# A change to a kernel

A Trainium2 kernel in raw Bass. Each change is traced through the code before it is run; then its result is given, and at the end why.

## The inputs

From the reference program:

~~~python
kernel_name = 'mk_conv_seq_d2_conv_nhwc256_r4_bc2a24'
~~~

The reference program's inputs, by name, type and shape:

~~~text
x: float32 [32, 56, 56, 64]
L0_conv_W: float32 [3, 3, 64, 64]
L0_conv_b: float32 [64]
L1_conv_ln1_g: float32 [64]
L1_conv_ln1_b: float32 [64]
L1_conv_wqkv: float32 [64, 192]
L1_conv_bqkv: float32 [192]
L1_conv_wo: float32 [64, 64]
L1_conv_bo: float32 [64]
L1_conv_ln2_g: float32 [64]
L1_conv_ln2_b: float32 [64]
L1_conv_w1: float32 [64, 256]
L1_conv_bm1: float32 [256]
L1_conv_w2: float32 [256, 64]
L1_conv_bm2: float32 [64]
~~~

## The kernel

This version passes the check below. Parts that the changes do not touch are left out, as marked.

~~~python
from contextlib import ExitStack
import concourse.bass as bass
from concourse import mybir
from concourse.alu_op_type import AluOpType as ALU
ACT = mybir.ActivationFunctionType
AX = mybir.AxisListType
F32 = mybir.dt.float32
F32R = mybir.dt.float32r
BF16 = mybir.dt.bfloat16
U32 = mybir.dt.uint32
C = 64
IMG = 56
NW = 7
WS = IMG // NW
R = NW * NW
RT = WS * WS
ST = NW * RT
NT = R * RT
HEADS = 8
HD = C // HEADS
TOPK = 4
PADW = IMG + 2
RND = 12582912.0
LEVELS = 7.0
EPS = 1e-5
HG = 4
NG = HEADS // HG
NP3 = 3 * HG * HD
VC = 18
VW = 4 * VC
STEPS = 2 * R
RING = NW
ST_LAG = 3
PV_LAG = 4
AHEAD = 2
LEAD = 18
END = STEPS + LEAD
P_AT, P_EVERY = 18, 6
F_AT, F_EVERY = 60, 7
X_AT, X_EVERY = 62, 5
ROUTE_AT = 62
A_LOAD, B_LOAD = 70, 6
QK_DMAS, V_DMAS = 3, 4
KV_DMAS = 5
def p_item(h):
    return [(k, h - P_AT - P_EVERY * k) for k in range(NW) if 0 <= h - P_AT - P_EVERY * k <= 10]
def f_item(h):
    return [(s, h - F_AT - F_EVERY * s) for s in range(NW) if 0 <= h - F_AT - F_EVERY * s <= 13]
def x_item(h):
    return [(k, h - X_AT - X_EVERY * k) for k in range(NW) if 0 <= h - X_AT - X_EVERY * k <= 3]
def live(m, kind):
    return m >= 0 if kind == "lead" else m < STEPS if kind == "last" else True
def place(m):
    return m % STEPS // R, m % R
def group_end(m):
    return m % NW % 2 == 1 or m % NW == NW - 1
def groups(m):
    return m // NW * 4 + m % NW // 2
def build(nc, io):
    x, out = io["x"], io["out"]
    PAIRS = x.shape[0]
    with ExitStack() as ctx:
        def sb(name, shape, dt=F32):
            return ctx.enter_context(nc.sbuf_tensor(name, shape, dt))
        def sem(name):
            return ctx.enter_context(nc.semaphore(name))
        def dram(name, shape):
            return nc.dram_tensor(name, shape, F32, kind="Internal").ap()
        qk_d = dram("qk_d", (PAIRS, 2, 2 * C, 3, NT))
        v_d = dram("v_d", (PAIRS, 2, RT, R, VW))
        xi_d = dram("xi_d", (PAIRS, NW, 2 * C, ST))
        max_d = dram("max_d", (RING, HEADS // 2, 128))
        ident = sb("ident", [128, 128])
        pick = sb("pick", [128, 128])
# ... lines 75 to 91 left out
        xin = sb("xin", [128, ST])
        xi = sb("xi", [128, ST], F32R)
        sq = sb("sq", [128, ST])
        rs = sb("rs", [128, ST])
        xh = sb("xh", [128, ST])
        stg = sb("stg", [128, 2, 2, ST], F32R)
        vstg = sb("vstg", [128, 4, 2, VW])
        rx = sb("rx", [128, R])
        reg = sb("reg", [C, 2, 2, R])
        lg = sb("lg", [R, 2, R])
        top = sb("top", [R, 2, 8])
        topi = sb("topi", [R, 2, 8], U32)
        idx = [sb(f"idx{i}", [1, R * TOPK], U32) for i in range(2)]
        ks = [sb(f"ks{i}", [128, NG, R, RT], F32R) for i in range(2)]
        vs = [sb(f"vs{i}", [128, R, VW]) for i in range(2)]
        qm = [sb(f"qm{i}", [128, NW, NG, HG, RT], F32R) for i in range(2)]
        kg = [sb(f"kg{i}", [128, NG, TOPK, RT], F32R) for i in range(RING)]
        vg = [sb(f"vg{i}", [128, 2 * VW + 16]) for i in range(RING)]
        mx = [sb(f"mx{i}", [128, 32]) for i in range(2)]
        tr = [sb(f"tr{i}", [128, 32]) for i in range(2)]
        pt = [sb(f"pt{i}", [128, 2, 512]) for i in range(2)]
        um0 = sb("um0", [128, NW, ST])
        um1 = sb("um1", [128, 2, ST])
        rc = sb("rc", [128, 2, ST])
        xf = sb("xf", [128, 2, ST])
        x2 = sb("x2", [128, 2, ST])
        st2 = sb("st2", [128, ST])
        nm2 = sb("nm2", [128, ST])
        hid = sb("hid", [128, 4, ST])
        ot = sb("ot", [128, 2, ST])
        raw = um0[:].rearrange("p s t -> p (s t)")
        wqk_raw, wv_raw, w1_raw, wo_raw = raw[:, 0:128], raw[:, 128:192], raw[:, 192:448], raw[:, 448:576]
        wconv_f, wpos, wneg = (raw[:, 576 + 576 * i:1152 + 576 * i].rearrange("p (m b) -> p m b", b=C) for i in range(3))
        ps = ctx.enter_context(nc.psum_tensor("ps", [128, 8, 512], F32))
        names = """w_loaded zeroed const_ready diag_ready wabs sign_ready zero2 small_full small_ready folded
            xq_done xq_ready conv_full xi_ready center_full sq_ready var_full lnv_ready rs_ready xh_ready rx_ready
            qk_full h_ready l_ready v_full v_ready xi_stored qk_staged v_staged
            reg_full reg_ready logit_full lg_ready top_ready topi_ready
            kd_ready kp_ready vg_ready sm_full mx_ready tr_ready st_full pt_ready u_full u_ready um_ready
            sum_full lns_ready rcs_ready un_ready y_full x2_ready xc2_full sq2_ready var2_full lnv2_ready rs2_ready
            nm2_ready h_full z_ready hid_ready o_full ot_ready waited x_loaded x_abs""".split()
        S = {n: sem(n) for n in names}
        q_loaded = [sem(f"q_loaded{i}") for i in range(2)]
        kv_loaded = [sem(f"kv_loaded{i}") for i in range(2)]
        idx_loaded = [sem(f"idx_loaded{i}") for i in range(2)]
        hopped = [sem(f"hopped{i}") for i in range(2)]
        row_ready = [sem(f"row_ready{i}") for i in range(RING)]
        xf_loaded = [sem(f"xf_loaded{i}") for i in range(2)]
        out_stored = [sem(f"out_stored{i}") for i in range(2)]
        tables = []
        block = ctx.enter_context(nc.Block())
        def merged(m, u):
            i, r = place(m)
            t0 = (m % NW - u + 1) * RT
            strip = um0[:, r // NW] if i == 0 else um1[:, r // NW % 2]
            return strip[:, t0:t0 + u * RT].rearrange("p (u t) -> p u t", u=u)
        def settled(eng):
            eng.sem_inc(S["waited"], 1)
        def load_table(act):
            act.add_instruction(mybir.InstLoadActFuncSet(name=f"I-{4000000 + len(tables)}", act_func_set_id=6, engine=mybir.EngineType.Activation, ins=[], outs=[]))
            tables.append(1)
        def stored_before(s):
            return s // 2
        def per_pair(b):
            return len(range(b, NW, 2))
        def gather_ready(eng, p, m):
            i, r = place(m)
            if r == 0:
                pair = p + m // STEPS
                eng.wait_ge(kv_loaded[i], (pair + 1) * (16 * KV_DMAS))
                settled(eng)
                eng.wait_ge(idx_loaded[i], (pair + 1) * 16)
                settled(eng)
        def regions(eng, regs, m, first, n):
            i, r = place(m)
            eng.load(regs[0:n], idx[i][0:1, r * TOPK + first:r * TOPK + first + n])
            return [eng.snap(t, min_val=0, max_val=R - 1) for t in regs[0:n]]
        def gathered(eng, p, m):
            for name in ("kd_ready", "kp_ready", "vg_ready"):
                eng.wait_ge(S[name], p * STEPS + m)
                settled(eng)
        def queries(eng, q, c, heads):
            i, s = c // NW, c % NW
            src = qk_d[bass.ds(q, 1), i, 0:C, :, ST * s:ST * s + ST].rearrange("o (g h d) q (s t) -> g h (o d q) s t", g=NG, h=HG, s=NW)
            for g, h in heads:
                eng.dma_start(qm[c % 2][24 * h:24 * h + 24, :, g, h, :].bitcast(F32), src[g, h]).then_inc(q_loaded[c % 2], 16)
        def keys_values(eng, q, i, n):
            if n < 3:
                src = qk_d[bass.ds(q, 1), i, C:2 * C, n // 2, :].rearrange("o (g c) n -> (o c) g n", g=NG)
                dst = ks[i][n:NP3:3].rearrange("p g r t -> p g (r t)").bitcast(F32)
            else:
                src = v_d[bass.ds(q, 1), i].rearrange("o t r n -> (o t) (r n)")
                dst = vs[i][64 * (n - 3):64 * (n - 3) + 64].rearrange("p r n -> p (r n)")
            eng.dma_start(dst, src).then_inc(kv_loaded[i], 16)
        def loads(eng, p, h, kind):
            t, c = h % NW, h // NW
            if t in (3, 4, 5) and live((c + 1) * NW, kind):
                if t == 3 and not (kind == "lead" and c < 1):
                    eng.wait_ge(S["st_full"], (p * STEPS + c * NW) * 2)
                    settled(eng)
                queries(eng, p + (c + 1) // 14, (c + 1) % 14, [(g, h) for g in range(NG) for h in range(HG)][(t - 3) * 3:(t - 2) * 3])
            if kind == "loop":
                if h == A_LOAD:
                    staged_all(eng, p + 1)
                    gathered(eng, p, R)
                if 0 <= h - A_LOAD < 2 * KV_DMAS and (h - A_LOAD) % 2 == 0:
                    keys_values(eng, p + 1, 0, (h - A_LOAD) // 2)
            local = h if kind == "lead" else h - STEPS
            if local >= 0 and kind != "last":
                if local == B_LOAD and kind != "lead":
                    gathered(eng, p, STEPS)
                if 0 <= local - B_LOAD < 2 * KV_DMAS and (local - B_LOAD) % 2 == 0:
                    keys_values(eng, p if kind == "lead" else p + 1, 1, (local - B_LOAD) // 2)
        def first_loads(eng):
            staged_all(eng, 0)
            queries(eng, 0, 0, [(g, h) for g in range(NG) for h in range(HG)])
            for n in range(KV_DMAS):
                keys_values(eng, 0, 0, n)
        def staged_all(eng, q):
            eng.wait_ge(S["qk_staged"], (q + 1) * (16 * QK_DMAS * NW))
            settled(eng)
            eng.wait_ge(S["v_staged"], (q + 1) * (16 * V_DMAS * NW))
            settled(eng)
        def steps(eng, step, before):
            before()
            for h in range(LEAD):
                step(0, h, "lead")
            with eng.Fori(0, PAIRS - 1) as p:
                for h in range(LEAD, END):
                    step(p, h, "loop")
            for h in range(LEAD, END):
                step(PAIRS - 1, h, "last")
        @block.sync
        def _(sp):
            n = [0]
            def load(dst, src):
                sp.dma_start(dst, src).then_inc(S["w_loaded"], 16)
                n[0] += 1
            def col(i, src, rows=2):
                for h in range(rows):
                    load(cols[64 * h:64 * h + 64, i:i + 1], src.rearrange("(p o) -> p o", o=1))
            def load_x(q, k):
                sp.wait_ge(S["xq_done"], 1 + q * NW + k)
                settled(sp)
                sp.dma_start(xin[:], x[bass.ds(q, 1), :, ST * k:ST * k + ST].rearrange("o p n -> (o p) n")).then_inc(S["x_loaded"], 16)
            def stage(q, h):
                for k, off in p_item(h):
                    cut = slice(ST * k, ST * k + ST)
                    if off == 2:
                        sp.wait_ge(S["xi_ready"], q * NW + k + 1)
                        settled(sp)
                        sp.dma_start(xi_d[bass.ds(q, 1), k].rearrange("o p n -> (o p) n"), xi[:].bitcast(F32)).then_inc(S["xi_stored"], 16)
                    def part(slot, rows, low):
                        dst = qk_d[bass.ds(q, 1), :, 0:rows, slot, cut].rearrange("o i c n -> (o c) i n")
                        sp.dma_start(dst, stg[0:rows, low].bitcast(F32)).then_inc(S["qk_staged"], 16)
                    def value(i, half):
                        dst = v_d[bass.ds(q, 1), i, :, NW * k + half:NW * k + NW:2].rearrange("o t r n -> (o t) r n")
                        sp.dma_start(dst, vstg[64 * half:64 * half + 64, 0:4 - half, i, :]).then_inc(S["v_staged"], 16)
                    if off == 7:
                        sp.wait_ge(S["l_ready"], q * (2 * NW) + 2 * k + 2)
                        settled(sp)
                        part(0, 2 * C, 0)
                        part(1, 2 * C, 1)
                    if off == 8:
                        part(2, C, 0)
                        sp.wait_ge(S["v_ready"], q * NW + k + 1)
                        settled(sp)
                        value(0, 0)
                    if off == 9:
                        value(0, 1)
                        value(1, 0)
                    if off == 10:
                        value(1, 1)
            def route(q, i):
                sp.wait_ge(S["topi_ready"], q + 1)
                settled(sp)
                sp.dma_start(idx[i][0:1, :].rearrange("o (y k) -> o y k", k=TOPK), topi[:, i, 0:TOPK]).then_inc(idx_loaded[i], 16)
            def step(p, h, kind):
                T = p * STEPS + h
                t, c = h % NW, h // NW
                m = h - 1
                if live(m, kind):
                    sp.wait_ge(hopped[m % 2], (p * R + m // 2 + 1) * 16)
                    settled(sp)
                    sp.dma_start(qm[m // NW % 2][NP3:NP3 + 1, m % NW].rearrange("o g h t -> o (g h t)").bitcast(F32),
                                 max_d[m % RING].rearrange("j p -> (j p)").unsqueeze(0)).then_inc(row_ready[m % RING], 16)
                if live(h, kind):
                    sp.wait_ge(S["tr_ready"], T + 1)
                    settled(sp)
                    sp.dma_start(max_d[h % RING].rearrange("j (b n) -> b j n", n=32), tr[h % 2][0:128:8, :]).then_inc(hopped[h % 2], 16)
                if kind == "loop":
                    stage(p + 1, h)
                    if h == A_LOAD - 2:
                        gathered(sp, p, R)
                        route(p + 1, 0)
                    for k, off in x_item(h):
                        if off == 0:
                            next_x(p, k)
                local = h if kind == "lead" else h - STEPS
                if local >= 0 and kind != "last":
                    q = p if kind == "lead" else p + 1
                    if local == B_LOAD - 2:
                        if kind != "lead":
                            gathered(sp, p, STEPS)
                        route(q, 1)
                if kind != "lead":
                    for s, off in f_item(h):
                        if off == 1:
                            sp.wait_ge(S["x2_ready"], 2 + p * NW + s - 1 if s else 2 + p * NW - 1)
                            settled(sp)
                            sp.dma_start(xf[:, s % 2], xi_d[bass.ds(p, 1), s].rearrange("o p n -> (o p) n")).then_inc(xf_loaded[s % 2], 16)
                        if off == 13:
                            sp.wait_ge(S["ot_ready"], 1 + p * NW + s + 1)
                            settled(sp)
                            sp.dma_start(out[bass.ds(p, 1), :, s:s + 1].rearrange("o p s n -> (o p) (s n)"), ot[:, s % 2]).then_inc(out_stored[s % 2], 16)
            def next_x(p, k):
                sp.wait_ge(S["xq_done"], 1 + (p + 2) * NW + k)
                settled(sp)
                sp.dma_start(xin[:], x[bass.ds((p + 2) % PAIRS, 1), :, ST * k:ST * k + ST].rearrange("o p n -> (o p) n")).then_inc(S["x_loaded"], 16)
            def before():
                for k in range(NW):
                    load_x(0, k)
                for h in range(P_AT, A_LOAD):
                    stage(0, h)
                for k in range(NW):
                    load_x(1, k)
                route(0, 0)
            sp.wait_ge(S["zeroed"], 1)
            W = io["L0_conv_W"].rearrange("m b i o -> i (m b) o")
            for h in range(2):
                d = slice(64 * h, 64 * h + 64)
                load(wconv_f[d], W)
                load(wqk_raw[d], io["L1_conv_wqkv"][:, 0:2 * C])
# ... lines 325 to 348 left out
        def _(pool):
            Z = S["zero2"]
# ... lines 351 to 355 left out
            v = pick[:].rearrange("p (m b) -> p m b", m=4)
            for e, span in ((0, slice(0, 8)), (1, slice(8, 16)), (0, slice(16, 32))):
                w = span.stop - span.start
                pool.affine_select(out=v[:, :, span], in_=v[:, :, span], compare_op=ALU.not_equal, fill=1.0, base=-16 - e,
                                   pattern=[[-32, 4], [0, w]], channel_multiplier=1).then_inc(Z, 1)
            pool.wait_ge(Z, 6)
            pool.sem_inc(S["const_ready"], 1)
            held = [[pool.alloc_register(f"pool_region{j}_{k}") for k in range(TOPK)] for j in range(RING)]
            def fetch(p, m):
                i, r = place(m)
                if r == 0:
                    pool.wait_ge(idx_loaded[i], (p + m // STEPS + 1) * 16)
                    settled(pool)
                pool.load(held[m % RING], idx[i][0:1, r * TOPK:r * TOPK + TOPK])
            def chosen(m, first):
                return [pool.snap(t, min_val=0, max_val=R - 1) for t in held[m % RING][first:]]
            def keys(p, m, kind):
                slot = m % RING
                if live(m - RING, kind) and not (kind == "last" and m >= STEPS):
                    pool.wait_ge(S["st_full"], (p * STEPS + m - RING + 1) * 2)
                    settled(pool)
                if m >= AHEAD:
                    pool.wait_ge(S["vg_ready"], p * STEPS + m - AHEAD)
                    settled(pool)
                i, r = place(m)
                if r == 0:
                    pool.wait_ge(kv_loaded[i], (p + m // STEPS + 1) * (16 * KV_DMAS))
                    settled(pool)
                for k, region in enumerate(chosen(m, 2)):
                    j = pool.tensor_copy(kg[slot][0:NP3, :, 2 + k, :],
                                         ks[place(m)[0]][0:NP3, :, bass.ds(region, 1), :].rearrange("p g o t -> p g (o t)"))
                j.then_inc(S["kp_ready"], 1)
            def values(p, m, kind):
                slot = m % RING
                if live(m - RING, kind):
                    pool.wait_ge(S["u_full"], p * STEPS + m - RING + 1)
                    settled(pool)
                ahead = m + AHEAD + 1
                pool.wait_ge(S["kp_ready"], p * STEPS + (min(ahead, STEPS) if kind == "last" else ahead))
                settled(pool)
                for k, region in enumerate(chosen(m, 0)):
                    rows = slice(64 * (k % 2), 64 * (k % 2) + 64)
                    j = pool.tensor_copy(vg[slot][rows, (k // 2) * VW:(k // 2 + 1) * VW],
                                         vs[place(m)[0]][rows, bass.ds(region, 1), :].rearrange("p o n -> p (o n)"))
                j.then_inc(S["vg_ready"], 1)
            def quantize(count, conv, done, k, off):
                if off == 2:
                    pool.wait_ge(S["x_abs"], count + 1)
                    settled(pool)
                    if done is not None:
                        pool.wait_ge(S["vg_ready"], done)
                        settled(pool)
                    pool.tensor_scalar(xin[:], xin[:], LEVELS, RND, ALU.min, ALU.add).then_inc(S["xq_ready"], 1)
                if off == 3:
                    pool.wait_ge(S["xq_ready"], count + 1)
                    settled(pool)
                    if done is not None:
                        pool.wait_ge(S["vg_ready"], done)
                        settled(pool)
                    if conv is not None:
                        pool.wait_ge(S["conv_full"], conv)
                        settled(pool)
                    pool.tensor_scalar(xT[:, 1 + WS * k:1 + WS * k + WS, 1:1 + IMG], xin[:].rearrange("p (y k) -> p y k", k=IMG),
                                       RND, None, ALU.subtract).then_inc(S["xq_done"], 1)
            def step(p, h, kind):
                if kind == "loop":
                    for k, off in x_item(h - 1):
                        if off == 2:
                            pool.wait_ge(S["xq_ready"], (p + 2) * NW + k + 1)
                            settled(pool)
                        if off == 3:
                            pool.wait_ge(S["xq_done"], 1 + (p + 2) * NW + k + 1)
                            settled(pool)
                if live(h + AHEAD, kind):
                    keys(p, h + AHEAD, kind)
                if live(h, kind):
                    values(p, h, kind)
                if live(h + AHEAD + 1, kind):
                    fetch(p, h + AHEAD + 1)
                if kind == "loop":
                    for k, off in x_item(h):
                        quantize((p + 2) * NW + k, (p + 2) * NW if k == 0 else None, p * STEPS + h + 1, k, off)
            def before():
                pool.sem_inc(S["xq_done"], 1)
                pool.wait_ge(S["zeroed"], 1)
                for q in range(2):
                    for k in range(NW):
                        for off in (2, 3):
                            quantize(q * NW + k, NW if q and k == 0 else None, None, k, off)
                pool.wait_ge(S["xq_done"], 1 + 2 * NW)
                for m in range(AHEAD + 1):
                    fetch(0, m)
                for m in range(AHEAD):
                    keys(0, m, "lead")
            steps(pool, step, before)
        @block.vector
        def _(v):
# ... lines 453 to 456 left out
            def link(ins):
                ch[0] += 1
                ins.then_inc(S["diag_ready"], 1)
                v.wait_ge(S["diag_ready"], ch[0])
            for t in (wv, wo, mean_w, made):
                v.memset(t[:], 0.0)
            v.memset(wconv[:], 0.0)
            v.memset(xT[:], 0.0)
            v.memset(vstg[:], 1.0)
            for t in mx:
                v.memset(t[:], 0.0)
            for t in vg:
                v.memset(t[:], 1.0)
            for t in qm:
                v.memset(t[:].rearrange("p s g h t -> p (s g h t)").bitcast(F32), 0.0)
            for t in kg:
                v.memset(t[:].rearrange("p g k t -> p (g k t)").bitcast(F32), -1.0)
            link(v.memset(rx[:], 0.0))
            v.memset(epst, EPS)
            v.memset(mean_w[0:64, 0:64], 1.0 / C)
            v.memset(mean_w[64:128, 64:128], 1.0 / C).then_inc(S["zeroed"], 1)
            v.wait_ge(S["const_ready"], 1)
            v.wait_ge(S["zeroed"], 1)
            link(v.tensor_tensor(center_w[:], ident[:], mean_w[:], ALU.subtract))
            v.tensor_copy(center_r[:], center_w[:])
            blocks = ident[:].rearrange("p (j b) -> p j b", j=4)
            v.tensor_reduce(parts[:, 0:4], blocks[:, :, 8:16], AX.X, ALU.add)
            link(v.tensor_copy(parts[:, 4:8], blocks[:, :, 17]))
            v.tensor_reduce(second[:], parts[:], AX.X, ALU.add)
            v.wait_ge(S["w_loaded"], 16 * WEIGHT_DMAS)
            v.tensor_reduce(wsum[:], wconv_f.rearrange("p m b -> p (m b)"), AX.X, ALU.add, apply_absolute_value=True).then_inc(S["wabs"], 1)
            v.tensor_scalar(wpos, wconv_f, 0.0, None, ALU.is_gt)
            v.tensor_scalar(wqk[:], wqk_raw, g1, None, ALU.mult)
            link(v.tensor_scalar(wneg, wconv_f, 0.0, None, ALU.is_lt))
            for h in range(2):
                d = slice(64 * h, 64 * h + 64)
                v.tensor_tensor(wconv[d, :, d], wpos[d], wneg[d], ALU.subtract)
            v.tensor_scalar(wv[:], wv[:], g1, None, ALU.mult)
# ... lines 495 to 497 left out
            v.tensor_tensor(bqk, ps[:, 0, 1:2], bqk0, ALU.add)
            v.tensor_scalar(bq64[0:C], ps[0:C, 0, 1:2], bqk0[0:C], float(RT), ALU.add, ALU.mult)
            v.tensor_scalar(bk64[0:C], ps[0:C, 0, 2:3], bk0[0:C], float(RT), ALU.add, ALU.mult)
            v.tensor_tensor(bv[0:C], ps[0:C, 0, 3:4], bv0[0:C], ALU.add)
            v.tensor_tensor(bm1a, ps[:, 0, 4:5], bm1a0, ALU.add)
# ... lines 503 to 505 left out
            link(v.tensor_tensor(bmid, bconv, bo, ALU.add))
            v.sem_inc(S["small_ready"], 1)
            v.wait_ge(S["small_full"], 2)
            link(v.tensor_tensor(kappa, ps[:, 0, 7:8], bmid, ALU.add))
            link(v.tensor_tensor(blast, kappa, bm2, ALU.add))
            v.sem_inc(S["small_ready"], 1)
            v.wait_ge(S["small_full"], 3)
            v.tensor_copy(ckappa, ps[:, 0, 8:9]).then_inc(S["folded"], 1)
            def keys(p, m, kind):
                slot = m % RING
                if live(m - RING, kind) and not (kind == "last" and m >= STEPS):
                    v.wait_ge(S["st_full"], (p * STEPS + m - RING + 1) * 2)
                    settled(v)
                gather_ready(v, p, m)
                for k, region in enumerate(regions(v, regs, m, 0, 2)):
                    j = v.tensor_copy(kg[slot][0:NP3, :, k, :],
                                      ks[place(m)[0]][0:NP3, :, bass.ds(region, 1), :].rearrange("p g o t -> p g (o t)"))
                j.then_inc(S["kd_ready"], 1)
            def strip_ahead(q, h):
                for k, off in p_item(h):
                    n = q * NW + k
                    if off == 3:
                        v.wait_ge(S["rs_ready"], n + 1)
                        v.scalar_tensor_tensor(xh[:], ps[:, 6, 0:ST], cbs, rs[:], ALU.add, ALU.mult).then_inc(S["xh_ready"], 1)
                        v.wait_ge(S["xh_ready"], n + 1)
                        v.tensor_reduce(rx[:, NW * k:NW * k + NW], xh[:].rearrange("p (n t) -> p n t", n=NW), AX.X, ALU.add).then_inc(S["rx_ready"], 1)
                    if off in (5, 6):
                        i = off - 5
                        v.wait_ge(S["h_ready"], n * 2 + i + 1)
                        v.scalar_tensor_tensor(stg[:, 1, i], ps[:, 5 + 2 * i, 0:ST], bqk, stg[:, 0, i].bitcast(F32), ALU.add, ALU.subtract).then_inc(S["l_ready"], 1)
                    if off == 6:
                        if not (isinstance(n, int) and n == 0):
                            v.wait_ge(S["v_staged"], n * (16 * V_DMAS))
                        v.wait_ge(S["v_full"], n + 1)
                        for d, m0, m1 in ((slice(0, 128), 0, 3), (slice(0, 64), 3, 4)):
                            j = v.tensor_copy(vstg[d, m0:m1].rearrange("p m i (j c) -> p (m i j) c", c=VC)[:, :, 0:16],
                                              ps[d, 6, 128 * m0:128 * m1].rearrange("p (a c) -> p a c", c=16))
                        j.then_inc(S["v_ready"], 1)
# ... lines 544 to 564 left out
            def finish(p, h):
                for s, off in f_item(h):
                    n = p * NW + s
                    b = s % 2
                    if off in (2, 3):
                        i = off - 2
                        v.wait_ge(S["rcs_ready"], n * 2 + i + 1)
                        v.tensor_tensor(rc[:, i], rc[:, i], um0[:, s] if i == 0 else um1[:, b], ALU.mult).then_inc(S["un_ready"], 1)
                    if off == 4:
                        v.wait_ge(S["y_full"], n + 1)
# ... lines 575 to 588 left out
            def second_heads(p, m):
                i, r = place(m)
                u = 2 if m % NW % 2 else 1
                v.wait_ge(S["u_ready"], p * (4 * 14) + groups(m) + 1)
                settled(v)
                v.copy_predicated(merged(m, u), second[:].bitcast(U32).unsqueeze(2).broadcast_to([128, u, RT]),
                                  ps[:, 4, 0:128 * u].rearrange("p (u e t) -> p u e t", u=u, e=2)[:, :, 1]).then_inc(S["um_ready"], 1)
            def step(p, h, kind):
                T = p * STEPS + h
                if live(h, kind):
                    v.wait_ge(S["sm_full"], T + 1)
                    if live(h - 2, kind):
                        v.wait_ge(hopped[h % 2], (p * R + (h - 2) // 2 + 1) * 16)
                    v.tensor_reduce(mx[h % 2][:].rearrange("p (g j e) -> p g j e", g=2, j=2)[:, :, :, 0],
                                    ps[:, 0:2, :].rearrange("p g (j k) -> p g j k", j=2), AX.X, ALU.max).then_inc(S["mx_ready"], 1)
                if live(h + AHEAD, kind):
                    keys(p, h + AHEAD, kind)
                if live(h, kind):
                    v.wait_ge(S["mx_ready"], T + 1)
                    settled(v)
                    v.transpose(tr[h % 2][:], mx[h % 2][:]).then_inc(S["tr_ready"], 1)
                if kind == "loop":
                    strip_ahead(p + 1, h)
                    route(p + 1, h)
                if kind != "lead":
                    finish(p, h)
                m = h - PV_LAG
                if live(m, kind) and group_end(m):
                    second_heads(p, m)
            def before():
                for h in range(P_AT, ROUTE_AT + 6):
                    strip_ahead(0, h)
                    route(0, h)
                for m in range(AHEAD):
                    keys(0, m, "lead")
            steps(v, step, before)
        @block.scalar
        def _(act):
            load_table(act)
            def strip_ahead(q, h):
                for k, off in p_item(h):
                    n = q * NW + k
                    if off == 1:
                        act.wait_ge(S["conv_full"], n + 1)
                        if not (isinstance(n, int) and n == 0):
                            act.wait_ge(S["xi_stored"], n * 16)
                        act.activation(xi[:], ps[:, 5, 0:ST], ACT.Copy).then_inc(S["xi_ready"], 1)
                    if off == 2:
                        act.wait_ge(S["center_full"], n + 1)
                        act.activation(sq[:], ps[:, 6, 0:ST], ACT.Square, scale=cscale, bias=made[:, 13:14]).then_inc(S["sq_ready"], 1)
                    if off == 3:
                        act.wait_ge(S["var_full"], n + 1)
                        act.activation(rs[:], ps[:, 7, 0:ST], ACT.Ln, bias=epst).then_inc(S["lnv_ready"], 1)
                        act.wait_ge(S["lnv_ready"], n + 1)
                        act.activation(rs[:], rs[:], ACT.Exp, scale=-0.5, bias=lncs).then_inc(S["rs_ready"], 1)
                    if off in (5, 6):
                        i = off - 5
                        act.wait_ge(S["qk_full"], n * 2 + i + 1)
                        if i == 0 and not (isinstance(n, int) and n == 0):
                            act.wait_ge(S["qk_staged"], n * (16 * QK_DMAS))
                        act.activation(stg[:, 0, i], ps[:, 5 + 2 * i, 0:ST], ACT.Identity, bias=bqk).then_inc(S["h_ready"], 1)
            def magnitude(count):
                act.wait_ge(S["x_loaded"], (count + 1) * 16)
                act.activation(xin[:], xin[:], ACT.Abs, scale=LEVELS).then_inc(S["x_abs"], 1)
# ... lines 653 to 669 left out
            def hidden(p, h):
                for s, off in f_item(h):
                    n = p * NW + s
                    if off == 10:
                        for i in (2, 3, 0, 1):
                            if i < 2:
                                act.wait_ge(S["z_ready"], n * 2 + i + 1)
                            else:
                                act.wait_ge(S["h_full"], n * 4 + i + 1)
                            src = hid[:, i] if i < 2 else ps[:, (7, 5)[i - 2], 0:ST]
                            act.activation(hid[:, i], src, ACT.Gelu_apprx_tanh, bias=(bm1a, bm1b)[i // 2]).then_inc(S["hid_ready"], 1)
                        load_table(act)
            def step(p, h, kind):
                T = p * STEPS + h
                if kind == "loop":
                    strip_ahead(p + 1, h)
                    for k, off in x_item(h):
                        if off == 2:
                            magnitude((p + 2) * NW + k)
                if kind != "lead":
                    finish(p, h)
                m = h - ST_LAG
                if live(m, kind):
                    if live(m - 2, kind):
                        act.wait_ge(S["u_full"], T - ST_LAG - 2 + 1)
                    for c in range(2):
                        act.wait_ge(S["st_full"], (T - ST_LAG) * 2 + c + 1)
                        act.activation(pt[m % 2][:, c], ps[:, 2 + c, :], ACT.Exp, scale=float(HD) ** -0.5).then_inc(S["pt_ready"], 1)
                m = h - PV_LAG
                if live(m, kind) and group_end(m):
                    u = 2 if m % NW % 2 else 1
                    act.wait_ge(S["u_full"], T - PV_LAG + 1)
                    act.activation(merged(m, u), ps[:, 4, 0:128 * u].rearrange("p (u e t) -> p u e t", u=u, e=2)[:, :, 0], ACT.Copy).then_inc(S["u_ready"], 1)
                loads(act, p, h, kind)
                if kind != "lead":
                    hidden(p, h)
            def before():
                act.wait_ge(S["folded"], 1)
                act.activation(lncs, cscale, ACT.Ln)
                act.activation(made[:, 13:14], cbs, ACT.Identity, scale=cscale).then_inc(S["folded"], 1)
                act.wait_ge(S["folded"], 2)
                for k in range(NW):
                    magnitude(k)
                for h in range(P_AT, A_LOAD):
                    strip_ahead(0, h)
                for k in range(NW):
                    magnitude(NW + k)
                first_loads(act)
            steps(act, step, before)
        @block.tensor
        def _(pe):
            def small(dst, w, src, last=False):
                i = pe.matmul(dst, w, src, start=True, stop=True)
                if last:
                    i.then_inc(S["small_full"], 1)
            def strip_ahead(q, h, first):
                for k, off in p_item(h):
                    n = q * NW + k
                    if off == 0:
                        pe.wait_ge(S["xq_done"], 1 + q * NW + min(k + 2, NW))
                        if k:
                            pe.wait_ge(S["l_ready"], n * 2 - 1)
                        elif not first:
                            pe.wait_ge(S["ot_ready"], 1 + (q - 1) * NW)
                        for tap in range(9):
                            dy, dx = tap // 3, tap % 3
                            rhs = xT[:, k * WS + dy:k * WS + dy + WS, dx:dx + IMG].rearrange("p y (n c) -> p n y c", n=NW)
                            i = pe.matmul(ps[:, 5, 0:ST].rearrange("p (n y c) -> p n y c", n=NW, y=WS), wconv[:, tap, :], rhs, start=tap == 0, stop=tap == 8)
                        i.then_inc(S["conv_full"], 1)
                    if off == 1:
                        pe.wait_ge(S["xi_ready"], n + 1)
                        if k:
                            pe.wait_ge(S["v_ready"], n)
                        pe.matmul(ps[:, 6, 0:ST], center_r[:], xi[:], start=True, stop=True).then_inc(S["center_full"], 1)
                    if off == 2:
                        pe.wait_ge(S["sq_ready"], n + 1)
                        if k:
                            pe.wait_ge(S["l_ready"], n * 2)
                        pe.matmul(ps[:, 7, 0:ST], mean_w[:], sq[:], start=True, stop=True).then_inc(S["var_full"], 1)
                    if off == 4:
                        pe.wait_ge(S["xh_ready"], n + 1)
                        for i in range(2):
                            d = slice(64 * i, 64 * i + 64)
                            pe.matmul(ps[:, 5 + 2 * i, 0:ST], wqk[d], xh[d], start=True, stop=True).then_inc(S["qk_full"], 1)
                    if off == 5:
                        for m in range(4):
                            w = min(128, ST - 128 * m)
                            i = pe.matmul(ps[0:w, 6, 128 * m:128 * m + 128], xh[:, 128 * m:128 * m + w], wv[:], start=True, stop=True)
                        i.then_inc(S["v_full"], 1)
# ... lines 759 to 776 left out
            def finish(p, h, kind):
                for s, off in f_item(h):
                    n = p * NW + s
                    if off == 0:
# ... lines 781 to 788 left out
                        for i, src in enumerate((um0[:, s], um1[:, s % 2])):
                            pe.matmul(ps[:, 5 + i, 0:ST], pick[:], src, start=True, stop=True).then_inc(S["sum_full"], 1)
                    if off == 4:
                        pe.wait_ge(S["un_ready"], n * 2 + 2)
                        if s:
                            pe.wait_ge(S["z_ready"], n * 2)
                        for i in range(2):
                            j = pe.matmul(ps[64 * i:64 * i + 64, 6, 0:ST], wo[:], rc[:, i], start=True, stop=True)
                        j.then_inc(S["y_full"], 1)
                    if off == 12:
                        pe.wait_ge(S["hid_ready"], n * 4 + 2)
                        for i in range(2):
                            pe.matmul(ps[64 * i:64 * i + 64, 5, 0:ST], w2[:, 1, :], hid[:, 2 + i], start=True, stop=False)
                    if off == 13:
                        pe.wait_ge(S["hid_ready"], n * 4 + 4)
                        for i in range(2):
                            j = pe.matmul(ps[64 * i:64 * i + 64, 5, 0:ST], w2[:, 0, :], hid[:, i], start=False, stop=True)
                        j.then_inc(S["o_full"], 1)
                    if off == 5:
                        pe.wait_ge(S["x2_ready"], 1 + n + 1)
                        if s:
                            pe.wait_ge(S["hid_ready"], (n - 1) * 4 + 1)
                        pe.matmul(ps[:, 7, 0:ST], center_w[:], x2[:, s % 2], start=True, stop=True).then_inc(S["xc2_full"], 1)
                    if off == 6:
                        pe.wait_ge(S["sq2_ready"], n + 1)
                        pe.matmul(ps[:, 6, 0:ST], mean_w[:], st2[:], start=True, stop=True).then_inc(S["var2_full"], 1)
                    if off == 9:
                        pe.wait_ge(S["nm2_ready"], n + 1)
                        if s < NW - 1:
                            pe.wait_ge(S["lns_ready"], n * 2 + 4)
                        for i in range(2):
                            d = slice(64 * i, 64 * i + 64)
                            pe.matmul(ps[:, 5 + i, 0:ST], w1[d, 0:128], nm2[d], start=True, stop=True).then_inc(S["h_full"], 1)
                    if off == 10:
                        pe.wait_ge(S["z_ready"], n * 2 + 1)
                        for i in range(2):
                            d = slice(64 * i, 64 * i + 64)
                            pe.matmul(ps[:, (7, 5)[i], 0:ST], w1[d, 128:256], nm2[d], start=True, stop=True).then_inc(S["h_full"], 1)
            def scores(p, h):
                T = p * STEPS + h
                c, t, slot = h // NW, h % NW, h % RING
                if t == 0:
                    pe.wait_ge(q_loaded[c % 2], (p * NW + c // 2 + 1) * (16 * HEADS))
                pe.wait_ge(S["kd_ready"], T + 1)
                pe.wait_ge(S["kp_ready"], T + 1)
                if not (isinstance(T, int) and T == 0):
                    pe.wait_ge(S["mx_ready"], T)
                for g in range(NG):
                    for j in range(2):
                        i = pe.matmul(ps[:, g, 256 * j:256 * j + 256],
                                      qm[c % 2][0:NP3, t, g, 2 * j:2 * j + 2, :].rearrange("p h t -> p (h t)"),
                                      kg[slot][0:NP3, g].rearrange("p k t -> p (k t)"), start=True, stop=True)
                i.then_inc(S["sm_full"], 1)
            def turned(p, m):
                T = p * STEPS + m
                c, t, slot = m // NW, m % NW, m % RING
                pe.wait_ge(row_ready[slot], (p * 14 + c + 1) * 16)
                for b in range(2):
                    if not (isinstance(T, int) and T == 0):
                        pe.wait_ge(S["pt_ready"], (T - 1) * 2 + b + 1)
                    for g in range(NG):
                        i = pe.matmul(ps[:, 2 + b, 256 * g:256 * g + 256],
                                      kg[slot][0:NP3 + 1, g, 2 * b:2 * b + 2, :].rearrange("p k t -> p (k t)"),
                                      qm[c % 2][0:NP3 + 1, t, g].rearrange("p h t -> p (h t)"), start=True, stop=True)
                    i.then_inc(S["st_full"], 1)
            def attended(p, m):
                T = p * STEPS + m
                slot = m % RING
                pe.wait_ge(S["vg_ready"], T + 1)
                pe.wait_ge(S["pt_ready"], T * 2 + 2)
                u = m % NW % 2
                if u == 0 and not (isinstance(T, int) and T == 0):
                    pe.wait_ge(S["um_ready"], p * (4 * 14) + groups(m))
                for c in range(2):
                    for j in range(4):
                        i = pe.matmul(ps[32 * j:32 * j + 32, 4, 128 * u:128 * u + 128],
                                      vg[slot][:, c * VW + VC * j:c * VW + VC * j + 32],
                                      pt[m % 2][:, c, 128 * j:128 * j + 128], start=c == 0, stop=c == 1)
                i.then_inc(S["u_full"], 1)
            def step(p, h, kind):
                if live(h, kind):
                    scores(p, h)
                if live(h - ST_LAG, kind):
                    turned(p, h - ST_LAG)
                if live(h - PV_LAG, kind):
                    attended(p, h - PV_LAG)
                if kind == "loop":
                    strip_ahead(p + 1, h, False)
                    route(p, p + 1, h, False)
                if kind != "lead":
                    finish(p, h, kind)
            def before():
                pe.wait_ge(S["wabs"], 1)
# ... lines 882 to 887 left out
                small(ps[:, 0, 5:6], w1_raw[0:C, 128:256], b2[0:C])
                small(ps[:, 0, 6:7], center_w[:], bconv, last=True)
                pe.wait_ge(S["small_ready"], 1)
                small(ps[:, 0, 7:8], wo_raw[0:C], bv[0:C], last=True)
                pe.wait_ge(S["small_ready"], 2)
                small(ps[:, 0, 8:9], center_w[:], kappa, last=True)
                pe.wait_ge(S["folded"], 1)
                for h in range(P_AT, ROUTE_AT + 6):
                    strip_ahead(0, h, True)
                    route(0, 0, h, True)
            steps(pe, step, before)
WEIGHT_DMAS = 10 + 1 + 10 + 1 + 1 + 2 + 2 + 1 + 4 + 4
_INS = ["x", "L0_conv_W", "L0_conv_b", "L1_conv_ln1_g", "L1_conv_ln1_b", "L1_conv_wqkv", "L1_conv_bqkv",
        "L1_conv_wo", "L1_conv_bo", "L1_conv_ln2_g", "L1_conv_ln2_b", "L1_conv_w1", "L1_conv_bm1",
        "L1_conv_w2", "L1_conv_bm2"]
def kernel(**inputs):
# ... lines 904 to 909 left out
    for name in _INS:
# ... lines 911 to 915 left out
        io[name] = nc.dram_tensor(f"in_{name}", a.shape, _mybir.dt.from_np(a.dtype), kind="ExternalInput").ap()
    pairs = arrays["in_x"].shape[0]
    io["out"] = nc.dram_tensor("out_0", (pairs, 2 * C, NW, ST), _mybir.dt.float32, kind="ExternalOutput").ap()
# ... lines 919 to 923 left out
~~~

## The check

Each version is built for the chip and then run in the instruction-level simulator with its race detector on. The run must end, and the outputs must be finite and agree with the reference within bounds. A version can fail by a data race, a semaphore race, a deadlock, NaN or inf, wrong values, a read of memory that it has not written, or a refusal by the build. The simulator fills memory that was never written with NaN and refuses most reads of bytes that still belong to an earlier tile. The race detector takes semaphore waits and drains, with what follows from them, as order. Queue order serves between TensorE's matmuls and transposes, except in the row-tile case below; on another engine it does not order a compute instruction's write after an earlier compute instruction's read, whatever the distance. It also counts as data races, when nothing orders them, two engines on one PSUM bank and 32-partition quadrant, reads included; two matmuls from different row tiles of one tiling mode into one bank and quadrant; and two Pool instructions in which different Q7 cores both read or both write the same 16 partitions, the cores being counted from each operand's start partition. A wait on an engine's compute instruction covers its earlier compute instructions. Most reads of SBUF or PSUM bytes last written under another tensor's name are refused, padding included.

## Change 1, to the kernel above

~~~diff
--- before.py
+++ after.py
@@ -25,7 +25,8 @@
 EPS = 1e-5
 HG = 4
 NG = HEADS // HG
-NP3 = 3 * HG * HD
+HALF = 64
+NP3 = 3 * 2 * HD
 VC = 18
 VW = 4 * VC
 STEPS = 2 * R
@@ -41,7 +42,7 @@
 ROUTE_AT = 62
 A_LOAD, B_LOAD = 70, 6
 QK_DMAS, V_DMAS = 3, 4
-KV_DMAS = 5
+KV_DMAS = 8
 def p_item(h):
     return [(k, h - P_AT - P_EVERY * k) for k in range(NW) if 0 <= h - P_AT - P_EVERY * k <= 10]
 def f_item(h):
@@ -104,7 +105,7 @@
         idx = [sb(f"idx{i}", [1, R * TOPK], U32) for i in range(2)]
         ks = [sb(f"ks{i}", [128, NG, R, RT], F32R) for i in range(2)]
         vs = [sb(f"vs{i}", [128, R, VW]) for i in range(2)]
-        qm = [sb(f"qm{i}", [128, NW, NG, HG, RT], F32R) for i in range(2)]
+        qm = [sb(f"qm{i}", [128, NW, NG, 2, RT], F32R) for i in range(2)]
         kg = [sb(f"kg{i}", [128, NG, TOPK, RT], F32R) for i in range(RING)]
         vg = [sb(f"vg{i}", [128, 2 * VW + 16]) for i in range(RING)]
         mx = [sb(f"mx{i}", [128, 32]) for i in range(2)]
@@ -174,14 +175,16 @@
             i, s = c // NW, c % NW
             src = qk_d[bass.ds(q, 1), i, 0:C, :, ST * s:ST * s + ST].rearrange("o (g h d) q (s t) -> g h (o d q) s t", g=NG, h=HG, s=NW)
             for g, h in heads:
-                eng.dma_start(qm[c % 2][24 * h:24 * h + 24, :, g, h, :].bitcast(F32), src[g, h]).then_inc(q_loaded[c % 2], 16)
+                row = HALF * (h // 2) + 24 * (h % 2)
+                eng.dma_start(qm[c % 2][row:row + 24, :, g, h % 2, :].bitcast(F32), src[g, h]).then_inc(q_loaded[c % 2], 16)
         def keys_values(eng, q, i, n):
-            if n < 3:
-                src = qk_d[bass.ds(q, 1), i, C:2 * C, n // 2, :].rearrange("o (g c) n -> (o c) g n", g=NG)
-                dst = ks[i][n:NP3:3].rearrange("p g r t -> p g (r t)").bitcast(F32)
+            if n < 6:
+                part, term = n // 3, n % 3
+                src = qk_d[bass.ds(q, 1), i, C:2 * C, term // 2, :].rearrange("o (g j c) n -> j (o c) g n", g=NG, j=2)[part]
+                dst = ks[i][HALF * part + term:HALF * part + NP3:3].rearrange("p g r t -> p g (r t)").bitcast(F32)
             else:
                 src = v_d[bass.ds(q, 1), i].rearrange("o t r n -> (o t) (r n)")
-                dst = vs[i][64 * (n - 3):64 * (n - 3) + 64].rearrange("p r n -> p (r n)")
+                dst = vs[i][64 * (n - 6):64 * (n - 6) + 64].rearrange("p r n -> p (r n)")
             eng.dma_start(dst, src).then_inc(kv_loaded[i], 16)
         def loads(eng, p, h, kind):
             t, c = h % NW, h // NW
@@ -194,14 +197,14 @@
                 if h == A_LOAD:
                     staged_all(eng, p + 1)
                     gathered(eng, p, R)
-                if 0 <= h - A_LOAD < 2 * KV_DMAS and (h - A_LOAD) % 2 == 0:
-                    keys_values(eng, p + 1, 0, (h - A_LOAD) // 2)
+                if 0 <= h - A_LOAD < KV_DMAS:
+                    keys_values(eng, p + 1, 0, h - A_LOAD)
             local = h if kind == "lead" else h - STEPS
             if local >= 0 and kind != "last":
                 if local == B_LOAD and kind != "lead":
                     gathered(eng, p, STEPS)
-                if 0 <= local - B_LOAD < 2 * KV_DMAS and (local - B_LOAD) % 2 == 0:
-                    keys_values(eng, p if kind == "lead" else p + 1, 1, (local - B_LOAD) // 2)
+                if 0 <= local - B_LOAD < KV_DMAS:
+                    keys_values(eng, p if kind == "lead" else p + 1, 1, local - B_LOAD)
         def first_loads(eng):
             staged_all(eng, 0)
             queries(eng, 0, 0, [(g, h) for g in range(NG) for h in range(HG)])
@@ -273,8 +276,8 @@
                 if live(m, kind):
                     sp.wait_ge(hopped[m % 2], (p * R + m // 2 + 1) * 16)
                     settled(sp)
-                    sp.dma_start(qm[m // NW % 2][NP3:NP3 + 1, m % NW].rearrange("o g h t -> o (g h t)").bitcast(F32),
-                                 max_d[m % RING].rearrange("j p -> (j p)").unsqueeze(0)).then_inc(row_ready[m % RING], 16)
+                    sp.dma_start(qm[m // NW % 2][NP3:128:HALF, m % NW].rearrange("o g e t -> o (g e t)").bitcast(F32),
+                                 max_d[m % RING].rearrange("(j g) p -> j (g p)", j=2)).then_inc(row_ready[m % RING], 16)
                 if live(h, kind):
                     sp.wait_ge(S["tr_ready"], T + 1)
                     settled(sp)
@@ -382,8 +385,8 @@
                     pool.wait_ge(kv_loaded[i], (p + m // STEPS + 1) * (16 * KV_DMAS))
                     settled(pool)
                 for k, region in enumerate(chosen(m, 2)):
-                    j = pool.tensor_copy(kg[slot][0:NP3, :, 2 + k, :],
-                                         ks[place(m)[0]][0:NP3, :, bass.ds(region, 1), :].rearrange("p g o t -> p g (o t)"))
+                    j = pool.tensor_copy(kg[slot][:, :, 2 + k, :],
+                                         ks[place(m)[0]][:, :, bass.ds(region, 1), :].rearrange("p g o t -> p g (o t)"))
                 j.then_inc(S["kp_ready"], 1)
             def values(p, m, kind):
                 slot = m % RING
@@ -469,8 +472,8 @@
                 v.memset(t[:], 1.0)
             for t in qm:
                 v.memset(t[:].rearrange("p s g h t -> p (s g h t)").bitcast(F32), 0.0)
-            for t in kg:
-                v.memset(t[:].rearrange("p g k t -> p (g k t)").bitcast(F32), -1.0)
+            for t in ks:
+                v.memset(t[:].rearrange("p g r t -> p (g r t)").bitcast(F32), -1.0)
             link(v.memset(rx[:], 0.0))
             v.memset(epst, EPS)
             v.memset(mean_w[0:64, 0:64], 1.0 / C)
@@ -518,8 +521,8 @@
                     settled(v)
                 gather_ready(v, p, m)
                 for k, region in enumerate(regions(v, regs, m, 0, 2)):
-                    j = v.tensor_copy(kg[slot][0:NP3, :, k, :],
-                                      ks[place(m)[0]][0:NP3, :, bass.ds(region, 1), :].rearrange("p g o t -> p g (o t)"))
+                    j = v.tensor_copy(kg[slot][:, :, k, :],
+                                      ks[place(m)[0]][:, :, bass.ds(region, 1), :].rearrange("p g o t -> p g (o t)"))
                 j.then_inc(S["kd_ready"], 1)
             def strip_ahead(q, h):
                 for k, off in p_item(h):
@@ -835,22 +838,25 @@
                     pe.wait_ge(S["mx_ready"], T)
                 for g in range(NG):
                     for j in range(2):
-                        i = pe.matmul(ps[:, g, 256 * j:256 * j + 256],
-                                      qm[c % 2][0:NP3, t, g, 2 * j:2 * j + 2, :].rearrange("p h t -> p (h t)"),
-                                      kg[slot][0:NP3, g].rearrange("p k t -> p (k t)"), start=True, stop=True)
+                        d = slice(HALF * j, HALF * j + NP3)
+                        i = pe.matmul(ps[:, j, 256 * g:256 * g + 256], qm[c % 2][d, t, g].rearrange("p e t -> p (e t)"),
+                                      kg[slot][d, g].rearrange("p k t -> p (k t)"), start=True, stop=True)
                 i.then_inc(S["sm_full"], 1)
             def turned(p, m):
                 T = p * STEPS + m
                 c, t, slot = m // NW, m % NW, m % RING
                 pe.wait_ge(row_ready[slot], (p * 14 + c + 1) * 16)
+                if not (isinstance(T, int) and T == 0):
+                    pe.wait_ge(S["pt_ready"], (T - 1) * 2 + 2)
                 for b in range(2):
-                    if not (isinstance(T, int) and T == 0):
-                        pe.wait_ge(S["pt_ready"], (T - 1) * 2 + b + 1)
                     for g in range(NG):
-                        i = pe.matmul(ps[:, 2 + b, 256 * g:256 * g + 256],
-                                      kg[slot][0:NP3 + 1, g, 2 * b:2 * b + 2, :].rearrange("p k t -> p (k t)"),
-                                      qm[c % 2][0:NP3 + 1, t, g].rearrange("p h t -> p (h t)"), start=True, stop=True)
-                    i.then_inc(S["st_full"], 1)
+                        for j in range(2):
+                            d = slice(HALF * j, HALF * j + NP3 + 1)
+                            n = 256 * b + 128 * g
+                            i = pe.matmul(ps[:, 2 + j, n:n + 128], kg[slot][d, g, 2 * b:2 * b + 2, :].rearrange("p k t -> p (k t)"),
+                                          qm[c % 2][d, t, g].rearrange("p e t -> p (e t)"), start=True, stop=True)
+                            if b == 1 and g == 1:
+                                i.then_inc(S["st_full"], 1)
             def attended(p, m):
                 T = p * STEPS + m
                 slot = m % RING
@@ -863,7 +869,7 @@
                     for j in range(4):
                         i = pe.matmul(ps[32 * j:32 * j + 32, 4, 128 * u:128 * u + 128],
                                       vg[slot][:, c * VW + VC * j:c * VW + VC * j + 32],
-                                      pt[m % 2][:, c, 128 * j:128 * j + 128], start=c == 0, stop=c == 1)
+                                      pt[m % 2][:, j % 2, 256 * c + 128 * (j // 2):256 * c + 128 * (j // 2) + 128], start=c == 0, stop=c == 1)
                 i.then_inc(S["u_full"], 1)
             def step(p, h, kind):
                 if live(h, kind):
~~~

### Trace

1. The hunks in order.
- Constants: `HALF = 64`, `NP3 = 3 * 2 * HD` = 48 (was 96), `KV_DMAS` 5 to 8.
- `qm` becomes [128, 7, 2, 2, 64].
- `queries` puts head h at row `HALF * (h // 2) + 24 * (h % 2)`, column `h % 2`.
- `keys_values` makes six key DMAs and two value DMAs on `kv_loaded`.
- `loads` issues one per step for eight steps.
- The `sync` row DMA writes `qm` partitions `NP3:128:HALF`.
- Both `keys` copy 128 partitions; the -1.0 memset moves from `kg` to `ks`.
- `scores` uses 48-row halves, bank j, columns 256g.
- `turned` uses 49-row halves, bank 2+j, with one `pt_ready` wait and both `st_full` increments late.
- `attended` re-indexes `pt`.

2. Do q and k rows match? Query rows are (d q), so head pair j, member e, dim d, slot q sits at 64j + 24e + 3d + q. For keys, "(g j c)" with g=2, j=2 gives c=16, where c = 8e + d. `ks[i][HALF * part + term:HALF * part + NP3:3]` is 0+term to 48 for part 0, and 64+term to 112 for part 1. Each is 16 rows, at 64j + 3(8e+d) + term, the same row. `term // 2` gives key slots 0, 0, 1 against query slots 0, 1, 2: high·high, low·high, high·low, as before. Channel 32g+16j+8e+d is head 4g+2j+e, and `src[g, h]` has h = 2j+e. They agree.

3. Does the smaller block leave other heads out? In `qm[d, t, g]` column e has nonzero rows only at 24e to 24e+23 of the 48 rows of each half. The rest of those 48 rows is zero from the `qm` memset, as no DMA writes off the diagonal there. The two halves never mix, since each matmul takes 48 or 49 rows of one half. The values hold.

4. Key counts. `n < 6` covers 0..5 and values use n-6 = 0, 1, so eight DMAs make 128 increments, and both waiters use `16 * KV_DMAS`. Set 0 loads at h = 70..77, first needed by `keys` of m=98 at h=96. Set 1 loads at local 6..13, that is h = 104..111 in the loop (END = 116) and 6..13 in the lead (LEAD = 18), needed at h=47. `gathered(eng, p, R)` or `gathered(eng, p, STEPS)` still precedes the first overwrite, so no later set can meet an earlier wait.

5. Who writes rows 48..63 and 112..127 of `kg`? `kg` has no memset now. Each copy writes all 128 partitions, regions 0,1 by Vector and 2,3 by Pool. The `ks` source rows come from the -1.0 memset, which precedes the `zeroed` increment. Pool waits `zeroed`, and the key DMAs come after `folded` and the staging chain, so memset then DMA is ordered. DMAs never touch rows 48..63 or 112..127, and the -1 survives later pairs. `turned` reads rows 0..48 and 64..112, all written.

6. The maxima. `scores` puts (j, g) in `ps[:, j, 256 * g:...]`, rows (e t). The reduce reads bank first, so its column is 16j + 8g. After the 32×32 transpose, `tr[0:128:8]` gives index 2j+g per block, and `max_d` row 2j+g holds 128 (e t) values. Reading "(j g) p -> j (g p)" gives [2, 256]; the destination is partitions 48 and 112, with (g e t) contiguous, also [2, 256]. `turned` multiplies by -1 and subtracts the right head's maximum.

7. Row DMA races. It writes partitions 48 and 112; `queries` write 0..47 and 64..111, and `scores` read the same ranges. `turned` of m-14 is the earlier reader of that row. The DMA waits `hopped`, which follows `tr_ready`, `mx_ready`, `sm_full` of step m, issued on TensorE after that `turned`. `row_ready` still takes one DMA of 16 per step, matching `(p * 14 + c + 1) * 16`.

8. Row tiles. K of 48 or 49 at partitions 0 and 64 makes two 64-row tiles, which must not write one bank and quadrant unordered; the Trainium skill's PSUM page says such writes collide. `scores`: j=0 in bank 0, j=1 in bank 1. `turned`: banks 2 and 3. Within a bank the tile never changes, and every matmul is a complete start/stop group in its own columns. Operand starts 0 and 64 are legal; outputs are 256 and 128 columns. float32r on a half array is new here, and no printed rule forbids it.

9. Can `st_full` mislead ScalarE? Increments come at b=1, g=1 for j=0, then j=1. ScalarE waits 2m+1 to read bank 2, then 2m+2 for bank 3. Could the j=1 increment arrive first? The Trainium skill's TensorE page states that concurrent matmuls complete in program order, even across tiles. So 2m+1 means j=0 is finished, and its earlier writes are covered. The same holds for `sm_full` on the last matmul only. The detector's row-tile exception leaves some doubt, but `qk_full` already has two row tiles (`wqk[d]`, `xh[d]`) increment one semaphore with successive waits under that check.

10. The removed waits. Per-b waits on `pt_ready` 2T-1 and 2T became one on 2T ahead of every write; both banks are written in b=0, so both reads must be over, and they are. For m=0 it is skipped; for m=1 it waits 2. ScalarE reaches it from `st_full` of m-1 alone, so there is no cycle. `scores` keeps `mx_ready` T.

11. `attended`. `pt[:, j, 256b + 128g + 64e + t]` holds head pair (g, j). The new slice for loop index j takes bank j%2, g = j//2, b = c, pair 2g + (j%2) = j. `vg` column `VC * j` is the same pair. Key rows are regions 2b, 2b+1, as `vg` stores them.

12. Pool cores. `keys` now covers 96..127 by cores 6 and 7, while `values` with k=1 serves 96..127 by cores 2 and 3. Step h: `keys(h+2)` waits `vg_ready` ≥ h, so all earlier `values` ended; `values(h)` waits `kp_ready` ≥ h+3, so `keys(h+2)` ended. At h=0, m=2 waits 0 with no values before it. In "last", h=96 and 97 wait 98. `quantize` waits `vg_ready` h+1. Every pair is ordered.

13. `kg` slot reuse waits `(m - RING + 1) * 2` on `st_full`, with still two per step, the second on the last matmul. `queries` waits `(c * NW) * 2`, likewise valid. `qm` shrinks from 14336 to 7168 bytes per buffer, so space only falls. `route` is partly left out, and its banks are not judged.

14. No fault found. The riskiest new access is ScalarE's read of bank 2 on a count fed by two row tiles; it is closed by program-order completion and by bank choice `2 + j`. The forecast is that the version passes.

Verdict before the run: it passes the check (chance of passing: 86 in 100).

### Result

The version passed the check. It also gave the right result on a Trainium2 chip.

## Why change 1 passed

A near version failed with a data race:

~~~text
PsumBankConflict: PSUM bank conflict (core 0): PE WRITE(ps) and the earlier PE WRITE(ps) both use PSUM bank 3, partitions 0-31, and nothing orders them: the earlier instruction is PE instruction #154 and engine PE is only synchronized with PE instructions through #146. PSUM collision: two Tensor Engine matmuls from different row tiles (stationary operands at SBUF partitions 64 and 0, tiling mode 64x128) write the same PSUM bank quadrant (partitions 0-127 and 0-127) without ordering. The PE array runs different row tiles of one tiling mode concurrently; on trn2 this is NRT error 1004 (PSUM_COLLISION) at 4 or more fp32 columns per matmul and silently wrong sums at 1-2 columns.
[cut]
~~~

From that version to this one (the hunks that bear on the fault; one other is left out):

~~~diff
--- before.py
+++ after.py
@@ -849,13 +849,12 @@
                 if not (isinstance(T, int) and T == 0):
                     pe.wait_ge(S["pt_ready"], (T - 1) * 2 + 2)
-                for n in range(2):
+                for b in range(2):
                     for g in range(NG):
                         for j in range(2):
-                            b = (n + j) % 2
                             d = slice(HALF * j, HALF * j + NP3 + 1)
-                            i = pe.matmul(ps[:, 2 + b, 256 * g + 128 * j:256 * g + 128 * j + 128],
-                                          kg[slot][d, g, 2 * b:2 * b + 2, :].rearrange("p k t -> p (k t)"),
+                            n = 256 * b + 128 * g
+                            i = pe.matmul(ps[:, 2 + j, n:n + 128], kg[slot][d, g, 2 * b:2 * b + 2, :].rearrange("p k t -> p (k t)"),
                                           qm[c % 2][d, t, g].rearrange("p e t -> p (e t)"), start=True, stop=True)
-                            if n == 1 and g == 1:
+                            if b == 1 and g == 1:
                                 i.then_inc(S["st_full"], 1)
             def attended(p, m):
@@ -871,5 +870,5 @@
                         i = pe.matmul(ps[32 * j:32 * j + 32, 4, 128 * u:128 * u + 128],
                                       vg[slot][:, c * VW + VC * j:c * VW + VC * j + 32],
-                                      pt[m % 2][:, c, 128 * j:128 * j + 128], start=c == 0, stop=c == 1)
+                                      pt[m % 2][:, j % 2, 256 * c + 128 * (j // 2):256 * c + 128 * (j // 2) + 128], start=c == 0, stop=c == 1)
                 i.then_inc(S["u_full"], 1)
             def step(p, h, kind):
~~~

The easiest place to break is `turned`. Its halves of 49 rows start at partitions 0 and 64, so TensorE runs them as two row tiles that may be in flight together. The Trainium skill's PSUM page and the message give the deciding rule: matmuls of different row tiles of one tiling mode may not write one bank and quadrant unordered, and queue order does not help.

The line `ps[:, 2 + j, n:n + 128]` keeps it right. All j=0 matmuls write bank 2 and all j=1 matmuls write bank 3. `scores` does likewise with `ps[:, j, 256 * g:256 * g + 256]` in banks 0 and 1.

The near version chose the bank by key pair: `b = (n + j) % 2` with `ps[:, 2 + b, ...]`. At n=0 the tile at partition 64 (j=1) writes bank 3; at n=1 the tile at partition 0 (j=0) writes bank 3, with no wait between. The message names bank 3, operands at partitions 64 and 0, and tiling mode 64x128. The pair is likely one of these; it names only #154 as the earlier. Disjoint columns did not excuse it.

`attended` had to follow: it reads `pt[m % 2][:, j % 2, 256 * c + 128 * (j // 2):...]`, where that layout puts head pair j.

The trace in hindsight. The forecast was right. Step 8 decided it: the tile within a bank never changes. Steps 6 and 11 confirmed that the maxima and `attended` follow the new layout. Step 10 is false in "from `st_full` of m-1 alone": before that `Exp`, ScalarE also waits `u_full` for `attended` of m-3, which TensorE issues before `turned` of m, so there is still no cycle. The doubts in steps 8 and 9, float32r on half the array and two row tiles feeding `st_full`, are settled for this kernel by the simulator pass and the right result on the chip. Step 13 left the banks of `route` unjudged, since its lines are partly left out.

To carry over. When a full-array contraction is split into halves at partitions 0 and 64, list for each PSUM bank and quadrant which row tile writes it, and check that no two tiles of one tiling mode share one without a wait or an explicit drain, disjoint columns included. Then check that each reader of those banks uses the new layout.
